# A change to a kernel

A Trainium2 kernel in Tile for eight cores. Each change is traced through the code before it is run; then its result is given, and at the end why.

## The inputs

From the reference program:

~~~python
kernel_name = 'mk_xattn_ffn_d1_seqx_r8_8b2222'
~~~

The reference program's inputs, by name, type and shape, before any split over the cores:

~~~text
x: bfloat16 [8, 128, 128]
ctx_1024: bfloat16 [8, 120, 128]
L0_xattn_Wq: bfloat16 [128, 128]
L0_xattn_bq: bfloat16 [128]
L0_xattn_Wk: bfloat16 [128, 128]
L0_xattn_bk: bfloat16 [128]
L0_xattn_Wv: bfloat16 [128, 128]
L0_xattn_bv: bfloat16 [128]
L0_ffn_gate_w: bfloat16 [8, 128]
L0_ffn_w1: bfloat16 [8, 512, 128]
L0_ffn_w2: bfloat16 [8, 128, 512]
L0_ffn_w3: bfloat16 [8, 512, 128]
~~~

## The kernel

This version passes the check below.

~~~python
import math
import concourse.bass as bass
import concourse.tile as tile
from concourse import mybir
from concourse.libnrt import PhysicalAddress, get_dma_mask_from_physical, logical_to_physical_core_id
BF16 = mybir.dt.bfloat16
F32 = mybir.dt.float32
ALU = mybir.AluOpType
ACT = mybir.ActivationFunctionType
ENG = mybir.EngineType
ALL = ("core_a", "core_b", "hbm")
GROUP = [list(range(8))]
POOL = [ENG.Pool]
S = 128
SK = 120
D = 128
E = 8
HC = 4
HP = 2
GROUPS = ((0, 1), (1, 2), (2, 3), (3, 5), (5, 6), (6, 8))
EARLY = 4
WBANK = (6, 7, 3, 4, 6, 7, 6, 6)
YBANK = (7, 7, 6, 7, 6, 7, 6, 7)
def sibling(arm):
    core = logical_to_physical_core_id(arm.logical ^ 1, arm.node_id_4)
    return get_dma_mask_from_physical(int(arm) % 128, core), PhysicalAddress.from_phys(core)
def input_shard_spec():
    return {
        "x": (ALL, None, None),
        "ctx_1024": (ALL, None, None),
        "L0_ffn_w1": (None, "hbm", None),
        "L0_ffn_w2": (None, None, "hbm"),
        "L0_ffn_w3": (None, "hbm", None),
    }
def kernel(tc: tile.TileContext, ins: dict, outs: list) -> None:
    nc = tc.nc
    out = outs[0]
    x = ins["x"][0]
    ctx = ins["ctx_1024"][0]
    col = lambda ap: ap.rearrange("(p o) -> p o", o=1)
    row = lambda ap: ap.rearrange("(o f) -> o f", o=1)
    scale = 1.0 / math.sqrt(D)
    wsrc = [ins["L0_ffn_w1"].rearrange("e (q c) f -> q e (c f)", c=2),
            ins["L0_ffn_w3"].rearrange("e (q c) f -> q e (c f)", c=2),
            ins["L0_ffn_w2"].rearrange("e d h -> d e h")]
    with tc.sbuf_pool(name="sb", bufs=1) as sb, tc.sbuf_pool(name="wk", bufs=4) as wk, \
            tc.psum_pool(name="ps", bufs=1) as pp, \
            tc.manual_schedule(engines={ENG.DVE, ENG.Activation, ENG.PE, ENG.Pool, ENG.SP}):
        def load(eng, shape, src, name):
            t = sb.tile(shape, BF16, name=name)
            eng.dma_start(out=t[:], in_=src)
            return t
        def ps(shape, dt, name, bank):
            return pp.tile(shape, dt, name=name, tag=f"bank{bank}")
        def spin(n):
            for _ in range(n):
                nc.tensor.matmul(pspin[:], lhsT=ones[:], rhs=ones[:], start=True, stop=True)
        wq_ = load(nc.sync, [D, D], ins["L0_xattn_Wq"][:, :], "wqw")
        ctxn = load(nc.sync, [SK, D], ctx, "ctxn")
        xn = load(nc.sync, [S, D], x, "xn")
        wk_ = load(nc.sync, [D, D], ins["L0_xattn_Wk"][:, :], "wkw")
        wn = {}
        for h in range(4):
            for m in range(3):
                wn[m, h] = load(nc.sync, [128, 2, 2 * D], wsrc[m][:, 2 * h:2 * h + 2, :], f"wn{m}{h}")
        nc.scalar.preload_act_table_set("natural_log_exp_and_others")
        ident = sb.tile([128, 128], BF16, name="ident")
        nc.vector.memset(ident[:], 0.0)
        ones = sb.tile([128, 128], BF16, name="ones")
        nc.vector.memset(ones[:], 1.0)
        eps = sb.tile([128, 1], F32, name="eps")
        nc.vector.memset(eps[:], 1e-5)
        nc.gpsimd.affine_select(out=ident[:], in_=ident[:], compare_op=ALU.not_equal, fill=1.0,
                                base=0, pattern=[[-1, 128]], channel_multiplier=1)
        bk_ = load(nc.gpsimd, [D, 1], col(ins["L0_xattn_bk"][:]), "bk")
        bq_ = load(nc.gpsimd, [D, 1], col(ins["L0_xattn_bq"][:]), "bq")
        wv_ = load(nc.gpsimd, [D, D], ins["L0_xattn_Wv"][:, :], "wvw")
        bv_ = load(nc.gpsimd, [1, D], row(ins["L0_xattn_bv"][:]), "bv")
        gw = load(nc.gpsimd, [E, D], ins["L0_ffn_gate_w"][:, :], "gw")
        cen = sb.tile([128, 128], BF16, name="cen")
        nc.vector.tensor_scalar(cen[:], ident[:], -1.0 / D, None, ALU.add)
        identf = sb.tile([128, 128], F32, name="identf")
        nc.vector.tensor_copy(identf[:], ident[:])
        pspin = ps([128, 128], F32, "pspin", 5)
        spin(16)
        pwq = ps([D, D], F32, "pwq", 0)
        nc.tensor.matmul(pwq[:], lhsT=cen[:], rhs=wq_[:], start=True, stop=True)
        spin(2)
        wqc = sb.tile([D, D], BF16, name="wqc")
        nc.scalar.copy(wqc[:], pwq[:])
        pct = ps([D, SK], BF16, "pct", 1)
        nc.tensor.transpose(pct[:], ctxn[:], ident[:SK, :SK])
        spin(2)
        ctxT = sb.tile([D, SK], BF16, name="ctxT")
        nc.vector.tensor_copy(ctxT[:], pct[:])
        st = sb.tile([S, 6], F32, name="st")
        nc.vector.bn_stats(st[:], xn[:])
        pxt = ps([D, S], BF16, "pxt", 2)
        nc.tensor.transpose(pxt[:], xn[:], ident[:])
        spin(2)
        xT = sb.tile([D, S], BF16, name="xT")
        nc.vector.tensor_copy(xT[:], pxt[:])
        mv = sb.tile([S, 2], F32, name="mv")
        nc.vector.bn_aggr(mv[:], st[:])
        pk = ps([D, SK], F32, "pk", 0)
        nc.tensor.matmul(pk[:], lhsT=wk_[:], rhs=ctxT[:], start=True, stop=True)
        kT = sb.tile([D, SK], BF16, name="kT")
        nc.scalar.activation(kT[:], pk[:], ACT.Identity, bias=bk_[:])
        pq = ps([D, S], F32, "pq", 1)
        nc.tensor.matmul(pq[:], lhsT=wqc[:], rhs=xT[:], start=True, stop=True)
        spin(3)
        bqb = sb.tile([D, S], BF16, name="bqb")
        nc.vector.tensor_scalar(bqb[:], ones[:], bq_[:], None, ALU.mult)
        qT = sb.tile([D, S], BF16, name="qT")
        nc.vector.tensor_copy(qT[:], pq[:])
        lnv = sb.tile([S, 1], F32, name="lnv")
        nc.scalar.activation(lnv[:], mv[:, 1:2], ACT.Ln, bias=eps[:])
        std = sb.tile([S, 1], F32, name="std")
        nc.scalar.activation(std[:], lnv[:], ACT.Exp, scale=0.5)
        rstd = sb.tile([S, 1], F32, name="rstd")
        nc.scalar.activation(rstd[:], lnv[:], ACT.Exp, scale=-0.5)
        pb = ps([S, SK], F32, "pb", 2)
        nc.tensor.matmul(pb[:], lhsT=bqb[:], rhs=kT[:], start=True, stop=True)
        beta = sb.tile([S, SK], F32, name="beta")
        nc.scalar.activation(beta[:], pb[:], ACT.Copy, scale=std[:])
        nrs = sb.tile([S, 1], F32, name="nrs")
        nc.vector.tensor_scalar(nrs[:], rstd[:], -scale, None, ALU.mult)
        psc = ps([S, SK], F32, "psc", 0)
        nc.tensor.matmul(psc[:], lhsT=qT[:], rhs=kT[:], start=True, stop=True)
        s = sb.tile([S, SK], F32, name="s")
        nmax = sb.tile([S, 1], F32, name="nmax")
        nc.vector.tensor_tensor_reduce(out=s[:], in0=psc[:], in1=beta[:], scale=nrs[:], scalar=1e30,
                                       op0=ALU.add, op1=ALU.min, accum_out=nmax[:])
        pexp = sb.tile([S, SK], BF16, name="pexp")
        ssum = sb.tile([S, 1], F32, name="ssum")
        nc.scalar.activation(pexp[:], s[:], ACT.Exp, bias=nmax[:], scale=-1.0, accum_out=ssum[:])
        sends = []
        mine, every, wtp = [], [], []
        for lo, hi in GROUPS:
            a = sb.tile([128, hi - lo, 6, 128], BF16, name=f"mine{lo}")
            b = sb.tile([128, hi - lo, 6, 128], BF16, name=f"every{lo}")
            mine += [a[:, i] for i in range(hi - lo)]
            every += [b[:, i] for i in range(hi - lo)]
            sends.append((a, b))
        def wtrans(e, ms=(0, 1, 2)):
            if len(wtp) == e:
                wtp.append(ps([128, 6, 128], BF16, f"wt{e}", WBANK[e]))
            for m in ms:
                src = wn[m, e // 2][:, e % 2, :]
                src = src.rearrange("d (q c) -> c d q", c=2) if m == 2 else src.rearrange("q (c f) -> c q f", c=2)
                for c in range(2):
                    nc.tensor.transpose(wtp[e][:, 2 * m + c, :], src[c], ident[:])
        def evac(e, eng):
            (nc.scalar.copy if eng == "act" else nc.vector.tensor_copy)(mine[e], wtp[e][:])
        def exchange(moves, stream):
            with tc.collective(replica_groups=GROUP, shared_outs=[b[:] for _, b in moves], sems=len(moves),
                               stream=stream) as cc:
                for arm in tc.SwitchCoreId(POOL, n=128):
                    mask, to = sibling(arm)
                    for (a, b), sem in zip(moves, cc.sems):
                        cc.remote_dma_fused([bass.RemoteDMATransfer(
                            dma_engine_mask=mask, srcs=[bass.Src(a[:].rearrange("p e m f -> p (e m f)"))],
                            dsts=[bass.Dst(b[:].rearrange("p e m f -> p (e m f)"), rid=to.rid, pnc=to.pnc,
                                           write_sem=sem.sem)])])
                for (a, b), sem in zip(moves, cc.sems):
                    cc.wait_inc(sem, 16, acquire=[b[:]])
        wtrans(0)
        pv = ps([SK, D], F32, "pv", 1)
        nc.tensor.matmul(pv[:], lhsT=ctxT[:], rhs=wv_[:], start=True, stop=False)
        nc.tensor.matmul(pv[:], lhsT=ones[0:1, :SK], rhs=bv_[:], start=False, stop=True)
        v = sb.tile([SK, D], BF16, name="v")
        nc.scalar.copy(v[:], pv[:])
        wtrans(1)
        evac(0, "dve")
        evac(1, "act")
        rs = sb.tile([S, 1], F32, name="rs")
        nc.vector.reciprocal(rs[:], ssum[:])
        ppt = ps([SK, S], BF16, "ppt", 2)
        nc.tensor.transpose(ppt[:], pexp[:], ident[:])
        pT = sb.tile([SK, S], BF16, name="pT")
        nc.vector.tensor_copy(pT[:], ppt[:])
        wtrans(2, (0, 1))
        po = ps([S, D], F32, "po", 0)
        nc.tensor.matmul(po[:], lhsT=pT[:], rhs=v[:], start=True, stop=True)
        wtrans(2, (2,))
        evac(2, "act")
        pgw = ps([D, E], BF16, "pgw", 2)
        nc.tensor.transpose(pgw[:], gw[:], ident[:E, :E])
        wtrans(3)
        x1 = sb.tile([S, D], F32, name="x1")
        nc.vector.scalar_tensor_tensor(x1[:], po[:], rs[:], xn[:], ALU.mult, ALU.add)
        st2 = sb.tile([S, 6], F32, name="st2")
        nc.vector.bn_stats(st2[:], x1[:])
        mv2 = sb.tile([S, 2], F32, name="mv2")
        nc.vector.bn_aggr(mv2[:], st2[:])
        lnv2 = sb.tile([S, 1], F32, name="lnv2")
        nc.scalar.activation(lnv2[:], mv2[:, 1:2], ACT.Ln, bias=eps[:])
        rstd2 = sb.tile([S, 1], F32, name="rstd2")
        nc.scalar.activation(rstd2[:], lnv2[:], ACT.Exp, scale=-0.5)
        gwT = sb.tile([D, E], F32, name="gwT")
        nc.scalar.copy(gwT[:], pgw[:])
        x1c = sb.tile([S, D], F32, name="x1c")
        nc.vector.tensor_scalar(x1c[:], x1[:], mv2[:, 0:1], None, ALU.subtract)
        wtrans(4)
        px1c = ps([D, S], F32, "px1c", 5)
        nc.tensor.transpose(px1c[:], x1c[:], identf[:])
        x2 = sb.tile([S, D], BF16, name="x2")
        nc.vector.tensor_scalar(x2[:], x1c[:], rstd2[:], None, ALU.mult)
        px2 = ps([D, S], BF16, "px2", 1)
        nc.tensor.transpose(px2[:], x2[:], ident[:])
        x2T = sb.tile([D, S], BF16, name="x2T")
        nc.vector.tensor_copy(x2T[:], px2[:])
        warm = sb.tile([S, 1], F32, name="warm")
        nc.scalar.activation(warm[:], rstd2[:], ACT.Silu)
        x1cT = sb.tile([D, S], F32, name="x1cT")
        nc.vector.tensor_copy(x1cT[:], px1c[:])
        evac(3, "dve")
        evac(4, "dve")
        def wsl(e, hc, m):
            return (mine[e] if hc < HP else every[e])[:, 2 * m + hc % HP, :]
        def spans(e):
            return ((0, 2), (2, 4)) if e == E - 1 else ((0, HC),)
        def up_mm(e):
            h1 = ps([128, HC, S], F32, "h1", e % 3)
            h3 = ps([128, HC, S], F32, "h3", 3 + e % 3)
            for lo, hi in spans(e):
                for m, h in ((0, h1), (1, h3)):
                    for hc in range(lo, hi):
                        nc.tensor.matmul(h[:, hc, :], lhsT=wsl(e, hc, m), rhs=x2T[:], start=True, stop=True)
            return e, h1, h3
        def up_act(h):
            e, h1, h3 = h
            av = wk.tile([128, HC, S], BF16, name="av")
            gt = wk.tile([128, HC, S], BF16, name="gt")
            for lo, hi in spans(e):
                nc.scalar.activation(av[:, lo:hi], h1[:, lo:hi], ACT.Silu)
                nc.vector.tensor_mul(gt[:, lo:hi], av[:, lo:hi], h3[:, lo:hi])
            return gt
        def down(e, gt):
            y = ps([S, D], F32, "y", YBANK[e])
            for hc in range(HC):
                nc.tensor.matmul(y[:], lhsT=gt[:, hc, :], rhs=wsl(e, hc, 2),
                                 start=(hc == 0), stop=(hc == HC - 1))
            return y
        acc = [x1]
        def combine(e, y):
            last = e == E - 1
            nxt = sb.tile([S, D], BF16 if last else F32, name=f"acc{e}")
            if e < E - 2:
                yc = wk.tile([S, D], F32, name="yc")
                nc.scalar.activation(yc[:], y[:], ACT.Copy, scale=comb[:, e:e + 1])
                nc.gpsimd.tensor_add(nxt[:], yc[:], acc[0][:])
            else:
                nc.vector.scalar_tensor_tensor(nxt[:], y[:], comb[:, e:e + 1], acc[0][:], ALU.mult, ALU.add)
            acc[0] = nxt
        exchange(sends[:EARLY], "early")
        gts = {}
        h = up_mm(0)
        pg = ps([S, E], F32, "pg", 5)
        nc.tensor.matmul(pg[:], lhsT=x1cT[:], rhs=gwT[:], start=True, stop=True)
        wtrans(5)
        g = sb.tile([S, E], F32, name="g")
        nc.vector.tensor_copy(g[:], pg[:])
        top = sb.tile([S, 8], F32, name="top")
        nc.vector.max(top[:], g[:])
        gts[0] = up_act(h)
        df = sb.tile([S, 1], F32, name="df")
        nc.vector.tensor_scalar(df[:], top[:, 0:1], top[:, 1:2], 0.5, ALU.subtract, ALU.mult)
        half2 = sb.tile([S, E], F32, name="half2")
        nc.gpsimd.tensor_scalar(half2[:], g[:], top[:, 1:2], 0.5, ALU.is_ge, ALU.mult)
        sgn = sb.tile([S, E], F32, name="sgn")
        nc.gpsimd.tensor_scalar(sgn[:], g[:], top[:, 0:1], None, ALU.is_ge)
        nc.gpsimd.tensor_sub(sgn[:], sgn[:], half2[:])
        h = up_mm(1)
        evac(5, "dve")
        gts[1] = up_act(h)
        th = sb.tile([S, 1], F32, name="th")
        nc.scalar.activation(th[:], df[:], ACT.Tanh, scale=rstd2[:])
        comb = sb.tile([S, E], F32, name="comb")
        nc.vector.scalar_tensor_tensor(comb[:], sgn[:], th[:], half2[:], ALU.mult, ALU.add)
        wtrans(6)
        evac(6, "dve")
        gts[2] = up_act(up_mm(2))
        wtrans(7)
        evac(7, "act")
        exchange(sends[EARLY:], "late")
        for e in range(E):
            y = down(e, gts[e])
            if e + 3 < E:
                h = up_mm(e + 3)
                if e == 0:
                    gts[e + 3] = up_act(h)
                    combine(e, y)
                else:
                    combine(e, y)
                    gts[e + 3] = up_act(h)
            else:
                combine(e, y)
        allo = sb.tile([64, 8, 2 * D], BF16, name="allo")
        with tc.collective(replica_groups=GROUP, shared_outs=[allo[:]], sems=1, stream="out") as cc:
            inc = cc.remote_dma_broadcast_einops(allo[:], acc[0][:], remote_sem=cc.sems[0],
                                                 repeat="R (p c) f -> S p R (c f)", sizes={"c": 2})
            cc.wait_inc(cc.sems[0], inc, acquire=[allo[:]])
        nc.sync.dma_start(out=out.rearrange("b (p c) d -> p b (c d)", c=2), in_=allo[:])
~~~

## The check

Each version is built for the chip and then run in the instruction-level simulator with its race detector on. The run must end, and the outputs must be finite and agree with the reference within bounds. A version can fail by a data race, a semaphore race, a deadlock, NaN or inf, wrong values, a read of memory that it has not written, or a refusal by the build. The simulator fills memory that was never written with NaN and refuses most reads of bytes that still belong to an earlier tile. Tile gives a tile its slot at its first write; tiles of one tag take their slots in the order in which the code first writes them, while other ready work may be reordered; a deadlock over slots is found when the kernel is built.

## Change 1, to the kernel above

~~~diff
--- before.py
+++ after.py
@@ -17,10 +17,9 @@
 E = 8
 HC = 4
 HP = 2
-GROUPS = ((0, 1), (1, 2), (2, 3), (3, 5), (5, 6), (6, 8))
+GROUPS = ((0, 1), (1, 2), (2, 3), (3, 5), (5, 6), (6, 7), (7, 8))
 EARLY = 4
-WBANK = (6, 7, 3, 4, 6, 7, 6, 6)
-YBANK = (7, 7, 6, 7, 6, 7, 6, 7)
+WBANK = ("w6", "w7", 3, 4, "w6", "w7", "w6", "w7")
 def sibling(arm):
     core = logical_to_physical_core_id(arm.logical ^ 1, arm.node_id_4)
     return get_dma_mask_from_physical(int(arm) % 128, core), PhysicalAddress.from_phys(core)
@@ -45,13 +44,16 @@
             ins["L0_ffn_w2"].rearrange("e d h -> d e h")]
     with tc.sbuf_pool(name="sb", bufs=1) as sb, tc.sbuf_pool(name="wk", bufs=4) as wk, \
             tc.psum_pool(name="ps", bufs=1) as pp, \
+            tc.psum_pool(name="w6", bufs=1) as w6, tc.psum_pool(name="y6", bufs=1) as y6, \
+            tc.psum_pool(name="w7", bufs=1) as w7, tc.psum_pool(name="y7", bufs=1) as y7, \
             tc.manual_schedule(engines={ENG.DVE, ENG.Activation, ENG.PE, ENG.Pool, ENG.SP}):
         def load(eng, shape, src, name):
             t = sb.tile(shape, BF16, name=name)
             eng.dma_start(out=t[:], in_=src)
             return t
         def ps(shape, dt, name, bank):
-            return pp.tile(shape, dt, name=name, tag=f"bank{bank}")
+            pool = {"w6": w6, "w7": w7, "y6": y6, "y7": y7}.get(bank, pp)
+            return pool.tile(shape, dt, name=name, tag=f"bank{bank}")
         def spin(n):
             for _ in range(n):
                 nc.tensor.matmul(pspin[:], lhsT=ones[:], rhs=ones[:], start=True, stop=True)
@@ -208,13 +210,13 @@
         nc.vector.tensor_scalar(x2[:], x1c[:], rstd2[:], None, ALU.mult)
         px2 = ps([D, S], BF16, "px2", 1)
         nc.tensor.transpose(px2[:], x2[:], ident[:])
+        evac(3, "dve")
         x2T = sb.tile([D, S], BF16, name="x2T")
         nc.vector.tensor_copy(x2T[:], px2[:])
         warm = sb.tile([S, 1], F32, name="warm")
         nc.scalar.activation(warm[:], rstd2[:], ACT.Silu)
         x1cT = sb.tile([D, S], F32, name="x1cT")
         nc.vector.tensor_copy(x1cT[:], px1c[:])
-        evac(3, "dve")
         evac(4, "dve")
         def wsl(e, hc, m):
             return (mine[e] if hc < HP else every[e])[:, 2 * m + hc % HP, :]
@@ -237,7 +239,7 @@
                 nc.vector.tensor_mul(gt[:, lo:hi], av[:, lo:hi], h3[:, lo:hi])
             return gt
         def down(e, gt):
-            y = ps([S, D], F32, "y", YBANK[e])
+            y = ps([S, D], F32, "y", "y7" if e % 2 else "y6")
             for hc in range(HC):
                 nc.tensor.matmul(y[:], lhsT=gt[:, hc, :], rhs=wsl(e, hc, 2),
                                  start=(hc == 0), stop=(hc == HC - 1))
@@ -258,6 +260,7 @@
         h = up_mm(0)
         pg = ps([S, E], F32, "pg", 5)
         nc.tensor.matmul(pg[:], lhsT=x1cT[:], rhs=gwT[:], start=True, stop=True)
+        h1 = up_mm(1)
         wtrans(5)
         g = sb.tile([S, E], F32, name="g")
         nc.vector.tensor_copy(g[:], pg[:])
@@ -271,31 +274,29 @@
         sgn = sb.tile([S, E], F32, name="sgn")
         nc.gpsimd.tensor_scalar(sgn[:], g[:], top[:, 0:1], None, ALU.is_ge)
         nc.gpsimd.tensor_sub(sgn[:], sgn[:], half2[:])
-        h = up_mm(1)
         evac(5, "dve")
-        gts[1] = up_act(h)
+        gts[1] = up_act(h1)
         th = sb.tile([S, 1], F32, name="th")
         nc.scalar.activation(th[:], df[:], ACT.Tanh, scale=rstd2[:])
         comb = sb.tile([S, E], F32, name="comb")
         nc.vector.scalar_tensor_tensor(comb[:], sgn[:], th[:], half2[:], ALU.mult, ALU.add)
+        h = up_mm(2)
         wtrans(6)
-        evac(6, "dve")
-        gts[2] = up_act(up_mm(2))
-        wtrans(7)
-        evac(7, "act")
-        exchange(sends[EARLY:], "late")
+        gts[2] = up_act(h)
+        evac(6, "act")
+        exchange(sends[EARLY:EARLY + 2], "late")
         for e in range(E):
             y = down(e, gts[e])
             if e + 3 < E:
                 h = up_mm(e + 3)
-                if e == 0:
-                    gts[e + 3] = up_act(h)
-                    combine(e, y)
-                else:
-                    combine(e, y)
-                    gts[e + 3] = up_act(h)
+                combine(e, y)
+                gts[e + 3] = up_act(h)
             else:
                 combine(e, y)
+            if e == 0:
+                wtrans(7)
+                evac(7, "act")
+                exchange(sends[EARLY + 2:], "last")
         allo = sb.tile([64, 8, 2 * D], BF16, name="allo")
         with tc.collective(replica_groups=GROUP, shared_outs=[allo[:]], sems=1, stream="out") as cc:
             inc = cc.remote_dma_broadcast_einops(allo[:], acc[0][:], remote_sem=cc.sems[0],
~~~

### Trace

1. The hunks in order.
   - `GROUPS` splits (6, 8) into (6, 7) and (7, 8). `WBANK` becomes "w6", "w7", 3, 4, "w6", "w7", "w6", "w7". `YBANK` goes.
   - Four PSUM pools `w6`, `y6`, `w7`, `y7` are added, each `bufs=1`, and `ps` routes the string names to them.
   - `evac(3, "dve")` moves ahead of `x2T` on VectorE.
   - `down` takes y from `y6` or `y7` by parity.
   - `up_mm(1)` moves ahead of `wtrans(5)` and is held in `h1`; `up_mm(2)` moves ahead of `wtrans(6)`.
   - `evac(6)` moves to ScalarE. The late exchange is cut to `sends[EARLY:EARLY + 2]`.
   - Expert 7's transposes, evacuation and a third exchange "last" move into trip e = 0. `combine` now always precedes `up_act`.

2. Group indices. `sends` has 7 entries: experts 0, 1, 2, {3, 4}, 5, 6, 7. `sends[:4]` covers experts 0 to 4, `sends[4:6]` covers 5 and 6, `sends[6:]` covers 7. Every expert is sent once. `mine` and `every` still hold 8 entries, and `sems=len(moves)` gives 4, 2 and 1 semaphores. Each is waited on at 16 with `acquire=[b[:]]`. The SBUF total for `mine`/`every` is unchanged.

3. First reads of exchanged data. `up_mm(5)` at e = 2, `up_mm(6)` at e = 3 and `up_mm(7)` at e = 4 read `every[5]`, `every[6]`, `every[7]`. Their exchanges are written before the loop, before the loop, and at the end of trip 0. Each read has its producer earlier in the code.

4. Can the third exchange be starved? It needs `evac(7)` on ScalarE, which follows `up_act(3)`, which needs `up_mm(3)`, which needs `every[3]` from the early exchange. `up_mm(3)` uses banks 0 and 3, whose tiles from `up_mm(0)` are consumed by `up_act(0)` before the loop. `combine(0)` needs only `y` and `comb`, both earlier. No edge points back from trip 0 to expert 7, so no cycle appears.

5. Slots in the numbered tags. `up_mm(1)` takes banks 1 and 4. Bank 1 last held `px2`, read by the `x2T` copy; bank 4 held `wt3`, read by `evac(3)`. Both reads are earlier in VectorE's order and do not depend on `up_mm(1)`. `up_mm(2)` takes banks 2 and 5: `pgw` was read by the `gwT` copy, and `pg` by the `g` copy. First writes keep code order.

6. Slots of the string tags. `w6` holds wt0, wt4, wt6 in turn, with `evac(0)` and `evac(4)` written before the next transposes. `w7` holds wt1, wt5, wt7, with `evac(1)` and `evac(5)` before. `y6` holds y0, y2, y4, y6; y2 waits for the ScalarE read in `combine(0)`, which precedes it. No slot deadlock follows from these orders.

7. The moved `evac(3)`: its transposes `wtrans(3)` precede `px2` on TensorE, so its data is on the way before `x2T` needs the queue. `evac(6, "act")` is a ScalarE copy from PSUM to a bf16 SBUF tile, the same form as `evac(2, "act")`. Both are legal, since the narrow dtype is written to SBUF and only read from PSUM.

8. Operand names: the outer `h1` does not clash with the local `h1` inside `up_mm`, and `up_act(h1)` receives the tuple (1, h1, h3). Closed.

9. Does PSUM have room for the new pools? `pp` keeps tags bank0 to bank5. Each receives an `h1` or `h3` tile of [128, 4, 128] F32, that is 4 × 128 × 4 = 2048 bytes, one whole bank. So `pp` takes 6 × 2048 = 12288 bytes. Before the change it had tags bank0 to bank7, exactly 8 banks.

10. The four new pools are opened in the same `with` and live to the end beside `pp`. `w6` and `w7` hold [128, 6, 128] BF16 = 1536 bytes; `y6` and `y7` hold [128, 128] F32 = 512 bytes. In raw bytes, 12288 + 1536 + 512 + 1536 + 512 = 16384, exactly the 16 KiB per partition that the Trainium skill's PSUM page states. The sizes look chosen so that a `w` and a `y` tile share a bank.

11. Is a slot counted in raw bytes? In Tile a PSUM tile is padded to whole banks, and two live tiles never share a bank. Then each of the four pools costs 2048 bytes for its single slot: 6 + 4 = 10 banks, 20480 bytes, against 8 banks and 16384 bytes. The excess is 4096 bytes. A separate pool does not change the padding of its tile, and nothing printed passes an option that turns it off. The allocation cannot fit.

12. What if the slots were packed unpadded? Then wt7 and the odd y tiles would share bank 7. After `wtrans(7)`, ScalarE runs `evac(7, "act")` reading that bank, while TensorE goes on to `down(1)`, writing `y7` in the same bank and quadrants. The operands of `down(1)` are `gts[1]` and expert 1's weights, so no data edge orders it after `evac(7)`. The Trainium skill's PSUM page says that two engines on one bank × quadrant at once collide even at disjoint columns. Only a dependency added by bank across pools would keep them apart. This second hazard exists only if the build accepts the pools.

13. In the packed case the `has_written` bits would be no trouble: `wtrans(6)` and `wtrans(7)` lie wholly between accumulation groups in TensorE's order, and each `down` finishes its four matmuls without a transpose between.

14. Weighing. Group indices, semaphore counts, slot orders and the moved evacuations hold. The space sum does not: with padding to a bank, 10 banks are asked of 8, on every schedule and before any run. The bank collision of step 12 comes second and only if packing is allowed. The forecast is a refusal by the build for lack of PSUM space.

Verdict before the run: the build refuses it (chance of passing: 22 in 100).

### Result

The version was refused by the build.

~~~text
ValueError: Not enough space for pool "w7" with 2 kb per partition, max_allocated=0 in MemoryType.PSUM. There was 0 banks left
Pool allocated at kernel.py:58
~~~

## Trying a fix

Step 11 found it: `pp`, `w6` and `y6` take 6 + 1 + 1 banks, so the 2 kb of `w7` meets "0 banks left". A repair needs eight one-bank slots. By parity, wt and y tiles can share tags bank6 and bank7 of `pp`, keeping the new order.

~~~diff
--- before.py
+++ after.py
@@ -20,5 +20,5 @@
 GROUPS = ((0, 1), (1, 2), (2, 3), (3, 5), (5, 6), (6, 7), (7, 8))
 EARLY = 4
-WBANK = ("w6", "w7", 3, 4, "w6", "w7", "w6", "w7")
+WBANK = (6, 7, 3, 4, 6, 7, 6, 7)
 def sibling(arm):
     core = logical_to_physical_core_id(arm.logical ^ 1, arm.node_id_4)
@@ -45,6 +45,4 @@
     with tc.sbuf_pool(name="sb", bufs=1) as sb, tc.sbuf_pool(name="wk", bufs=4) as wk, \
             tc.psum_pool(name="ps", bufs=1) as pp, \
-            tc.psum_pool(name="w6", bufs=1) as w6, tc.psum_pool(name="y6", bufs=1) as y6, \
-            tc.psum_pool(name="w7", bufs=1) as w7, tc.psum_pool(name="y7", bufs=1) as y7, \
             tc.manual_schedule(engines={ENG.DVE, ENG.Activation, ENG.PE, ENG.Pool, ENG.SP}):
         def load(eng, shape, src, name):
@@ -53,6 +51,5 @@
             return t
         def ps(shape, dt, name, bank):
-            pool = {"w6": w6, "w7": w7, "y6": y6, "y7": y7}.get(bank, pp)
-            return pool.tile(shape, dt, name=name, tag=f"bank{bank}")
+            return pp.tile(shape, dt, name=name, tag=f"bank{bank}")
         def spin(n):
             for _ in range(n):
@@ -240,5 +237,5 @@
             return gt
         def down(e, gt):
-            y = ps([S, D], F32, "y", "y7" if e % 2 else "y6")
+            y = ps([S, D], F32, "y", 7 if e % 2 else 6)
             for hc in range(HC):
                 nc.tensor.matmul(y[:], lhsT=gt[:, hc, :], rhs=wsl(e, hc, 2),
~~~

Eight one-bank tags fit. Bank6 runs wt0, wt4, wt6, y0, y2, y4, y6; bank7 runs wt1, wt5, wt7, y1, y3, y5, y7. `evac(6)` is issued before `down(0)` and `evac(7)` before `down(1)`, neither depending on that y, so sharing adds no cycle and the slots keep ScalarE and TensorE apart. The remaining risk is the third exchange, "last", which the refusal kept from being run; its buffers and semaphore look sound. Chance of passing: 87 in 100.

The patched version passed the check.

The run confirms that eight one-bank tags fit and that the third exchange and the reordered evacuations pass together; no hunk was tested alone, and the patched version was not run on a chip. The patch cures the fault for the check. It gives up separate slots for the transposes and the `y` tiles: `down(1)` now waits for `evac(7)`, an order that step 12 wanted in a shared bank anyway.

## Why change 1 failed

Tile pads each PSUM tile to whole banks, and the Trainium skill's PSUM page gives eight banks per partition. A new pool that is open beside the others adds at least one whole bank, however small its tile. Before the change, the `y` tiles and the transposes of all experts but 2 and 3 took turns in tags bank6 and bank7 of the one pool `pp`, so the total stayed at eight.

On a chip. The build refuses this version, so no program exists and nothing reaches a chip.

The trace in hindsight. The forecast was right, for the right cause. Step 11 decided it, resting on the padding of each tile to a bank; its totals and the raw 16384 bytes of step 10 hold when recounted.

Step 4 says that `combine(0)` needs only `y` and `comb`; it also reads `acc[0]`, which is `x1` and is written earlier, so its conclusion stands.

The result settles the doubt between steps 10 and 11: slots are counted in whole banks. Step 12's collision was conditional on packing and was never run. In the patched version wt7 and `y1` take the same slot in turn, so the case does not arise. The group indices, the moved evacuations and the third exchange of steps 2 to 4 and 7 were not run in the refused version; they ran in the patched version, which passed.

To carry over. When a change adds PSUM pools or tags so that small tiles share a bank, count each slot as a whole 2 KiB bank and total them against 8; sharing a bank at the same time takes slices of one tile, not separate pools.
